# A change to a kernel

A Trainium2 kernel in Tile for eight cores. Each change is traced through the code before it is run; then its result is given, and at the end why.

## The reference

~~~python
import numpy as np
import jax
import jax.numpy as jnp
def _softmax(x, axis=-1):
    return jax.nn.softmax(x, axis=axis)
def _gelu(x):
    return jax.nn.gelu(x, approximate=True)
def _silu(x):
    return jax.nn.silu(x)
def _sigmoid(x):
    return jax.nn.sigmoid(x)
def _layernorm(x, axis=-1, eps=1e-05):
    m = jnp.mean(x, axis=axis, keepdims=True)
    v = jnp.var(x, axis=axis, keepdims=True)
    return (x - m) / jnp.sqrt(v + eps)
def _scatter_add(tgt, idx, src, axis=0):
    return tgt.at[idx].add(src)
def _segment_sum(src, seg, n):
    return jax.ops.segment_sum(src, seg, n)
kernel_name = 'mk_adaln_ffn_d1_seqx_r2_7ba202'
def setup_float32(seed: int=0):
    np.random.seed(seed)
    _w = jnp.asarray
    def _rec_inputs():
        import jax
        import jax.numpy as jnp
        _rk = jax.random.key(0)
        x = -0.0002071 + 1 * jax.random.normal(jax.random.fold_in(_rk, 1), (8, 512, 512), jnp.float32)
        _lenS = 512 - jax.random.randint(jax.random.fold_in(_rk, 7), (8,), 0, max(1, 512 // 4) + 1, jnp.int32)
        _lenS2 = 512 - jax.random.randint(jax.random.fold_in(_rk, 8), (8,), 0, max(1, 512 // 4) + 1, jnp.int32)
        cond_8 = jax.random.uniform(jax.random.fold_in(_rk, 11), (8, 8), jnp.float32, 0.0, 0.983423)
        return (x, cond_8)
    x, cond_8 = _rec_inputs()
    def _L0_cond_setup():
        import jax, jax.numpy as jnp
        import numpy as np
        R = 16
        ALPHA = 32.0
        SCALING = ALPHA / R
        key = jax.random.key(0)
        ks = jax.random.split(key, 6)
        B, T, C, O, E = (16, 750, 512, 512, 8)
        x = jax.random.normal(ks[0], (B, T, C), dtype=jnp.float32)
        w = jax.random.uniform(ks[1], (B, E), dtype=jnp.float32)
        W_base = jax.random.normal(ks[2], (O, C), dtype=jnp.float32) * 0.02
        b_base = jax.random.normal(ks[3], (O,), dtype=jnp.float32) * 0.02
        As = jax.random.normal(ks[4], (E, R, C), dtype=jnp.float32) * 0.02
        Bs = jax.random.normal(ks[5], (E, O, R), dtype=jnp.float32) * 0.02
        return {'x': x, 'w': w, 'W_base': W_base, 'b_base': b_base, 'As': As, 'Bs': Bs}
    _L0_cond_all = _L0_cond_setup()
    _L0_cond_in = {k: v for k, v in _L0_cond_all.items() if k in ('W_base', 'b_base', 'As', 'Bs')}
    del _L0_cond_all
    def _L0_ffn_setup():
        import jax, jax.numpy as jnp
        import numpy as np
        D_MODEL = 512
        D_FF = 2048
        N_EXPERTS = 8
        D_EXPERT = D_FF // N_EXPERTS
        TOP_K = 2
        LB_WEIGHT = 0.01
        B, S = (4, 1024)
        def _top_k_softmax(logits, k):
            vals, _ = jax.lax.top_k(logits, k)
            thresh = vals[..., -1:]
            masked = jnp.where(logits >= thresh, logits, -jnp.inf)
            return jax.nn.softmax(masked, axis=-1)
        key = jax.random.key(0)
        ks = jax.random.split(key, 8)
        x = jax.random.normal(ks[0], (B, S, D_MODEL), dtype=jnp.float32)
        w1 = jax.random.normal(ks[1], (N_EXPERTS, D_MODEL, D_EXPERT), dtype=jnp.float32) * (1.0 / np.sqrt(D_MODEL))
        b1 = jnp.zeros((N_EXPERTS, D_EXPERT), dtype=jnp.float32)
        w2 = jax.random.normal(ks[2], (N_EXPERTS, D_EXPERT, D_MODEL), dtype=jnp.float32) * (1.0 / np.sqrt(D_EXPERT))
        b2 = jnp.zeros((N_EXPERTS, D_MODEL), dtype=jnp.float32)
        centroids = jax.random.normal(ks[3], (N_EXPERTS, D_MODEL), dtype=jnp.float32) * 0.02
        w_route = jax.random.normal(ks[4], (N_EXPERTS, D_MODEL), dtype=jnp.float32) * (1.0 / np.sqrt(D_MODEL))
        return {'x': x, 'w1': w1, 'b1': b1, 'w2': w2, 'b2': b2, 'centroids': centroids, 'w_route': w_route}
    _L0_ffn_all = _L0_ffn_setup()
    _L0_ffn_in = {k: v for k, v in _L0_ffn_all.items() if k in ('w1', 'b1', 'w2', 'b2', 'centroids', 'w_route')}
    del _L0_ffn_all
    return {'x': x, 'cond_8': cond_8, 'L0_cond_W_base': _L0_cond_in['W_base'], 'L0_cond_b_base': _L0_cond_in['b_base'], 'L0_cond_As': _L0_cond_in['As'], 'L0_cond_Bs': _L0_cond_in['Bs'], 'L0_ffn_w1': _L0_ffn_in['w1'], 'L0_ffn_b1': _L0_ffn_in['b1'], 'L0_ffn_w2': _L0_ffn_in['w2'], 'L0_ffn_b2': _L0_ffn_in['b2'], 'L0_ffn_centroids': _L0_ffn_in['centroids'], 'L0_ffn_w_route': _L0_ffn_in['w_route']}
def reference_float32(x, cond_8, L0_cond_W_base, L0_cond_b_base, L0_cond_As, L0_cond_Bs, L0_ffn_w1, L0_ffn_b1, L0_ffn_w2, L0_ffn_b2, L0_ffn_centroids, L0_ffn_w_route):
    import jax
    import jax.numpy as jnp
    def _L0_cond_ref(x, w, W_base, b_base, As, Bs):
        import jax, jax.numpy as jnp
        import numpy as np
        R = 16
        ALPHA = 32.0
        SCALING = ALPHA / R
        out = jnp.einsum('btc,oc->bto', x, W_base) + b_base
        h = jnp.einsum('btc,erc->bter', x, As)
        lora = jnp.einsum('bter,eor,be->bto', h, Bs, w)
        return out + lora * SCALING
    def _L0_ffn_ref(x, w1, b1, w2, b2, centroids, w_route):
        import jax, jax.numpy as jnp
        import numpy as np
        D_MODEL = 512
        D_FF = 2048
        N_EXPERTS = 8
        D_EXPERT = D_FF // N_EXPERTS
        TOP_K = 2
        LB_WEIGHT = 0.01
        B, S = (4, 1024)
        def _top_k_softmax(logits, k):
            vals, _ = jax.lax.top_k(logits, k)
            thresh = vals[..., -1:]
            masked = jnp.where(logits >= thresh, logits, -jnp.inf)
            return jax.nn.softmax(masked, axis=-1)
        eps = 1e-12
        x_norm = x / jnp.maximum(jnp.linalg.norm(x, axis=-1, keepdims=True), eps)
        c_norm = centroids / jnp.maximum(jnp.linalg.norm(centroids, axis=-1, keepdims=True), eps)
        cos_scores = jnp.einsum('bsd,ed->bse', x_norm, c_norm)
        route_scores = jnp.einsum('bsd,ed->bse', x, w_route)
        logits = cos_scores + route_scores
        gates = _top_k_softmax(logits, TOP_K)
        h = jax.nn.gelu(jnp.einsum('bsd,edh->bseh', x, w1) + b1, approximate=False)
        expert_out = jnp.einsum('bseh,ehd->bsed', h, w2) + b2
        out = jnp.einsum('bse,bsed->bsd', gates, expert_out)
        return out
    x = x + _L0_ffn_ref(_L0_cond_ref(x, cond_8, L0_cond_W_base, L0_cond_b_base, L0_cond_As, L0_cond_Bs), L0_ffn_w1, L0_ffn_b1, L0_ffn_w2, L0_ffn_b2, L0_ffn_centroids, L0_ffn_w_route)
    return x
_drawn_inputs = setup_float32
def setup_float32(seed=0):
    import zlib
    import numpy as np
    out = dict(_drawn_inputs(seed))
    spreads = {'L0_ffn_b1': (0.0, 0.1), 'L0_ffn_b2': (0.0, 0.1)}
    factors = {}
    for name, (base, spread) in spreads.items():
        noise = np.random.default_rng([zlib.crc32(name.encode()), seed]).standard_normal(out[name].shape)
        drawn = base * np.exp(spread * noise) if base else spread * noise
        out[name] = jnp.asarray(drawn.astype(out[name].dtype))
    for name, factor in factors.items():
        out[name] = (out[name] * factor).astype(out[name].dtype)
    return out
def setup_inputs():
    return {k: jnp.asarray(v).astype(jnp.bfloat16) for k, v in setup_float32(0).items()}
def reference(**inputs):
    out = reference_float32(**{k: v.astype(jnp.float32) for k, v in inputs.items()})
    return jax.tree.map(lambda v: v.astype(jnp.bfloat16), out)
~~~

## The kernel

This version passes the check below.

~~~python
import concourse.bass as bass
from concourse import mybir
from concourse.libnrt import (
    PhysicalAddress,
    get_dma_mask_from_physical,
    logical_to_physical_core_id,
)
BF = mybir.dt.bfloat16
F32 = mybir.dt.float32
ALU = mybir.AluOpType
ACT = mybir.ActivationFunctionType
AX = mybir.AxisListType
def input_shard_spec():
    c = ("core_a", "core_b", "hbm")
    return {"x": (c, None, None), "cond_8": (c, None)}
def kernel(tc, ins, outs):
    nc = tc.nc
    out = outs[0]
    x_d = ins["x"]
    cond_d = ins["cond_8"]
    MT = mybir.EngineType
    with (
        tc.sbuf_pool(name="const", bufs=1) as cp,
        tc.tile_pool(name="dram", bufs=1, space=bass.MemoryType.DRAM) as dp,
        tc.psum_pool(name="psa", bufs=5) as psa,
        tc.psum_pool(name="pso", bufs=2) as pso,
        tc.psum_pool(name="pss", bufs=1) as pss,
    ):
        order = tc.manual_schedule(engines={MT.PE, MT.Activation, MT.DVE, MT.Pool, MT.SP})
        order.__enter__()
        x_sb = cp.tile([128, 4, 512], BF, name="x_sb")
        w_sb = cp.tile([128, 4, 512], BF, name="w_sb")
        a_sb = cp.tile([128, 512], BF, name="a_sb")
        b_sb = cp.tile([128, 8, 64], BF, name="b_sb")
        sm_sb = cp.tile([20, 128], BF, name="sm_sb")
        rw_sb = cp.tile([16, 512], BF, name="rw_sb")
        b2_sb = cp.tile([128, 512], BF, name="b2_sb")
        wc_sb = cp.tile([128, 1], BF, name="wc_sb")
        w1_sb = [cp.tile([128, 4, 256], BF, name=f"w1_{e}") for e in range(8)]
        w2_sb = [cp.tile([128, 2, 512], BF, name=f"w2_{e}") for e in range(8)]
        wview = ins["L0_cond_W_base"].rearrange("(k p) c -> p k c", p=128)
        xview = x_d[0].rearrange("(k p) c -> p k c", p=128)
        w1view = ins["L0_ffn_w1"].rearrange("e (k p) h -> e p k h", p=128)
        w2view = ins["L0_ffn_w2"].rearrange("e (k p) d -> e p k d", p=128)
        with nc.allow_non_contiguous_dma(reason="short runs of the low-rank factor"):
            nc.sync.dma_start(
                out=b_sb[:], in_=ins["L0_cond_Bs"].rearrange("e (p j) r -> p e (j r)", j=4)
            )
            nc.sync.dma_start(out=x_sb[:, 0:2], in_=xview[:, 0:2])
            nc.scalar.dma_start(
                out=wc_sb[:], in_=cond_d[0].unsqueeze(1).unsqueeze(2).to_broadcast([8, 16, 1])
            )
        nc.sync.dma_start(out=w_sb[:, 0:2], in_=wview[:, 0:2])
        nc.scalar.dma_start(out=sm_sb[0:4, :], in_=ins["L0_cond_b_base"].rearrange("(k p) -> k p", p=128))
        nc.sync.dma_start(out=a_sb[:], in_=ins["L0_cond_As"].rearrange("e r c -> (e r) c"))
        nc.sync.dma_start(out=w_sb[:, 2:4], in_=wview[:, 2:4])
        nc.sync.dma_start(out=x_sb[:, 2:4], in_=xview[:, 2:4])
        for e in range(8):
            nc.sync.dma_start(out=w1_sb[e][:], in_=w1view[e])
        for e in range(8):
            nc.sync.dma_start(out=w2_sb[e][:], in_=w2view[e])
        zero = cp.tile([128, 512], BF, name="zero")
        nc.vector.memset(zero[:], 0.0)
        warm = cp.tile([128, 1], BF, name="warm")
        nc.scalar.activation(warm[:], zero[:, 0:1], ACT.Gelu)
        ident = cp.tile([128, 128], BF, name="ident")
        nc.vector.memset(ident[:], 1.0)
        nc.gpsimd.affine_select(
            out=ident[:], in_=ident[:], pattern=[[-1, 128]], base=0, channel_multiplier=1,
            compare_op=ALU.is_equal, fill=0.0,
        )
        nc.vector.memset(b2_sb[:], 0.0)
        gT = cp.tile([128, 512], BF, name="gT")
        nc.vector.memset(gT[:], 0.0)
        mh = cp.tile([128, 4], F32, name="mh")
        nc.gpsimd.memset(mh[:], -0.5)
        ones = cp.tile([128, 1], BF, name="ones")
        nc.vector.memset(ones[:], 1.0)
        nc.gpsimd.dma_start(out=sm_sb[4:20, :], in_=ins["L0_ffn_b1"].rearrange("e (k p) -> (e k) p", p=128))
        nc.gpsimd.dma_start(out=rw_sb[0:8, :], in_=ins["L0_ffn_centroids"][:, :])
        nc.gpsimd.dma_start(out=rw_sb[8:16, :], in_=ins["L0_ffn_w_route"][:, :])
        nc.gpsimd.dma_start(out=b2_sb[0:8], in_=ins["L0_ffn_b2"][:, :])
        z_ps = pso.tile([128, 512], F32, name="z_ps", tag="o")
        for _ in range(6):
            nc.tensor.matmul(z_ps[:], lhsT=zero[:, 0:128], rhs=zero[:], start=True, stop=True)
        wc2 = cp.tile([128, 1], F32, name="wc2")
        nc.vector.tensor_scalar(wc2[:], wc_sb[:], 2.0, None, op0=ALU.mult)
        bt = cp.tile([128, 512], BF, name="bt")
        def btrans():
            bt_ps = psa.tile([128, 4, 128], BF, name="bt_ps", tag="a")
            bp = cp.tile([128, 4, 8, 16], BF, name="bp")
            nc.vector.tensor_copy(bp[:], b_sb.rearrange("p e (j r) -> p j e r", j=4))
            for j in range(4):
                nc.tensor.transpose(bt_ps[:, j], bp[:, j].rearrange("p e r -> p (e r)"), ident[:])
            btv = bt.rearrange("q (p j) -> q j p", j=4)
            nc.vector.tensor_scalar(btv[:, :, 0:64], bt_ps[:, :, 0:64], wc2[:], None, op0=ALU.mult)
            nc.scalar.activation(btv[:, :, 64:128], bt_ps[:, :, 64:128], ACT.Copy, scale=wc2[:])
        sm_c = cp.tile([128, 20], F32, name="sm_c")
        def bias_columns():
            sm_ps = pss.tile([128, 20], BF, name="sm_ps", tag="s")
            nc.tensor.transpose(sm_ps[:], sm_sb[:], ident[0:20, 0:20])
            nc.vector.tensor_copy(sm_c[:], sm_ps[:])
        weT = cp.tile([128, 4, 512], BF, name="weT")
        we = {}
        def weff_base(half):
            for c2 in range(2):
                we_ps = psa.tile([128, 2, 256], F32, name="we_ps", tag="a")
                we[half, c2] = we_ps
                for ci in range(2):
                    cs = slice((2 * c2 + ci) * 128, (2 * c2 + ci + 1) * 128)
                    for ki in range(2):
                        nc.tensor.matmul(
                            we_ps[:, ci, ki * 128:(ki + 1) * 128], lhsT=w_sb[:, 2 * half + ki, cs], rhs=ident[:],
                            start=(ci == 0 and ki == 0), stop=False,
                        )
        def weff_lora(half):
            for c2 in range(2):
                we_ps = we[half, c2]
                for ci in range(2):
                    cs = slice((2 * c2 + ci) * 128, (2 * c2 + ci + 1) * 128)
                    nc.tensor.matmul(
                        we_ps[:, ci], lhsT=a_sb[:, cs], rhs=bt[:, half * 256:(half + 1) * 256],
                        start=False, stop=(ci == 1),
                    )
                dst = weT[:, 2 * c2:2 * c2 + 2, half * 256:(half + 1) * 256]
                if c2:
                    nc.scalar.copy(dst, we_ps[:])
                else:
                    nc.vector.tensor_copy(dst, we_ps[:])
        xT = cp.tile([128, 4, 512], BF, name="xT")
        def xpose(q):
            for c2 in range(2):
                xt_ps = psa.tile([128, 2, 256], BF, name="xt_ps", tag="a")
                for ci in range(2):
                    for k in range(2):
                        nc.tensor.transpose(
                            xt_ps[:, ci, k * 128:(k + 1) * 128],
                            x_sb[:, 2 * q + k, (2 * c2 + ci) * 128:(2 * c2 + ci + 1) * 128], ident[:],
                        )
                dst = xT[:, 2 * c2:2 * c2 + 2, q * 256:(q + 1) * 256]
                if c2:
                    nc.scalar.copy(dst, xt_ps[:])
                else:
                    nc.vector.tensor_copy(dst, xt_ps[:])
        yT = cp.tile([128, 4, 512], BF, name="yT")
        sq = cp.tile([128, 4, 512], BF, name="sq")
        s2 = cp.tile([128, 2, 512], BF, name="s2")
        s1 = cp.tile([128, 512], BF, name="s1")
        def ymat(q, ocs):
            qs = slice(q * 256, (q + 1) * 256)
            for oc in ocs:
                y_ps = psa.tile([128, 256], F32, name="y_ps", tag="a")
                for cc in range(4):
                    nc.tensor.matmul(
                        y_ps[:], lhsT=weT[:, cc, oc * 128:(oc + 1) * 128], rhs=xT[:, cc, qs],
                        start=(cc == 0), stop=(cc == 3),
                    )
                if oc % 2:
                    nc.scalar.activation(yT[:, oc, qs], y_ps[:], ACT.Identity, bias=sm_c[:, oc:oc + 1])
                else:
                    nc.vector.tensor_scalar(yT[:, oc, qs], y_ps[:], sm_c[:, oc:oc + 1], None, op0=ALU.add)
        def squares(q):
            qs = slice(q * 256, (q + 1) * 256)
            nc.vector.tensor_tensor(sq[:, :, qs], yT[:, :, qs], yT[:, :, qs], op=ALU.mult)
            nc.vector.tensor_tensor(s2[:, :, qs], sq[:, 0:2, qs], sq[:, 2:4, qs], op=ALU.add)
            nc.vector.tensor_tensor(s1[:, qs], s2[:, 0, qs], s2[:, 1, qs], op=ALU.add)
        h = [cp.tile([128, 2, 512], BF, name=f"h{e}") for e in range(8)]
        def stage1(e, lo, hi):
            for hh in range(2):
                h_ps = psa.tile([128, hi - lo], F32, name="h_ps", tag="a")
                for oc in range(4):
                    nc.tensor.matmul(
                        h_ps[:], lhsT=w1_sb[e][:, oc, hh * 128:(hh + 1) * 128], rhs=yT[:, oc, lo:hi],
                        start=(oc == 0), stop=(oc == 3),
                    )
                nc.scalar.activation(
                    h[e][:, hh, lo:hi], h_ps[:], ACT.Gelu, bias=sm_c[:, 4 + 2 * e + hh:5 + 2 * e + hh]
                )
        btrans()
        xpose(0)
        weff_base(0)
        weff_lora(0)
        bias_columns()
        weff_base(1)
        ymat(0, (0,))
        weff_lora(1)
        ymat(0, (1,))
        xpose(1)
        sq16 = cp.tile([16, 512], F32, name="sq16")
        css = cp.tile([16, 1], F32, name="css")
        nc.scalar.activation(sq16[0:8, :], rw_sb[0:8, :], ACT.Square, accum_out=css[0:8, :])
        nc.gpsimd.tensor_scalar(css[0:8, :], css[0:8, :], 1e-24, None, op0=ALU.max)
        nc.gpsimd.tensor_tensor(css[0:8, :], css[0:8, :], mh[0:8, 0:1], op=ALU.pow)
        ymat(0, (2, 3))
        ymat(1, (0, 1))
        nc.vector.tensor_scalar(rw_sb[0:8, :], rw_sb[0:8, :], css[0:8, :], None, op0=ALU.mult)
        squares(0)
        ymat(1, (2, 3))
        rw_ps = pss.tile([128, 4, 16], BF, name="rw_ps", tag="s")
        for k in range(4):
            nc.tensor.transpose(rw_ps[:, k, :], rw_sb[:, k * 128:(k + 1) * 128], ident[0:16, 0:16])
        rwT = cp.tile([128, 4, 16], BF, name="rwT")
        nc.vector.tensor_copy(rwT[:], rw_ps[:])
        squares(1)
        stage1(0, 0, 256)
        stage1(1, 0, 256)
        lg_ps = pss.tile([128, 4, 17], F32, name="lg_ps", tag="s")
        for t in range(4):
            ts = slice(t * 128, (t + 1) * 128)
            for oc in range(4):
                nc.tensor.matmul(lg_ps[:, t, 0:16], lhsT=yT[:, oc, ts], rhs=rwT[:, oc], start=(oc == 0), stop=(oc == 3))
            nc.tensor.matmul(lg_ps[:, t, 16:17], lhsT=s1[:, ts], rhs=ones[:], start=True, stop=True)
        rn = cp.tile([128, 4, 1], F32, name="rn")
        nc.vector.tensor_scalar(rn[:], lg_ps[:, :, 16:17], 1e-24, None, op0=ALU.max)
        nc.gpsimd.tensor_tensor(rn[:, :, 0], rn[:, :, 0], mh[:], op=ALU.pow)
        lg = cp.tile([128, 4, 8], F32, name="lg")
        nc.vector.tensor_tensor(lg[:], lg_ps[:, :, 0:8], rn[:].to_broadcast([128, 4, 8]), op=ALU.mult)
        nc.vector.tensor_tensor(lg[:], lg[:], lg_ps[:, :, 8:16], op=ALU.add)
        srt = cp.tile([128, 4, 8], F32, name="srt")
        for t in range(4):
            nc.vector.max(srt[:, t, :], lg[:, t, :])
        dl = cp.tile([128, 4, 8], F32, name="dl")
        nc.vector.tensor_tensor(dl[:], lg[:], srt[:, :, 0:1].to_broadcast([128, 4, 8]), op=ALU.subtract)
        mk = cp.tile([128, 4, 8], F32, name="mk")
        nc.vector.tensor_tensor(mk[:], lg[:], srt[:, :, 1:2].to_broadcast([128, 4, 8]), op=ALU.is_ge)
        stage1(2, 0, 256)
        stage1(3, 0, 256)
        th = cp.tile([128, 4, 8], F32, name="th")
        nc.scalar.activation(th[:], dl[:], ACT.Tanh, scale=0.5)
        den = cp.tile([128, 4, 8], F32, name="den")
        nc.vector.tensor_scalar(den[:], th[:], -1.0, 1.0, op0=ALU.mult, op1=ALU.add)
        nc.vector.reciprocal(den[:], den[:])
        nc.vector.tensor_tensor(mk[:], mk[:], den[:], op=ALU.mult)
        ex = cp.tile([128, 4, 8], F32, name="ex")
        nc.vector.scalar_tensor_tensor(out=ex[:], in0=th[:], scalar=1.0, in1=mk[:], op0=ALU.add, op1=ALU.mult)
        sm = cp.tile([128, 4, 1], F32, name="sm")
        nc.vector.tensor_reduce(sm[:], ex[:], axis=AX.X, op=ALU.add)
        nc.vector.reciprocal(sm[:], sm[:])
        gate_b = cp.tile([128, 4, 8], BF, name="gate_b")
        nc.vector.tensor_tensor(gate_b[:], ex[:], sm[:].to_broadcast([128, 4, 8]), op=ALU.mult)
        for e in range(4, 7):
            stage1(e, 0, 256)
        gT_ps = pss.tile([8, 4, 128], BF, name="gT_ps", tag="s")
        for t in range(4):
            nc.tensor.transpose(gT_ps[:, t, :], gate_b[:, t, :], ident[:])
        nc.vector.tensor_copy(gT[0:8, :], gT_ps.rearrange("e t p -> e (t p)"))
        g_dram = dp.tile([8, 512], BF, name="g_dram")
        nc.sync.dma_start(out=g_dram[:], in_=gT[0:8, :])
        gb = cp.tile([128, 8, 512], BF, name="gb")
        for q in range(2):
            nc.sync.dma_start(
                out=gb[:, :, q * 256:(q + 1) * 256],
                in_=g_dram[:, q * 256:(q + 1) * 256].unsqueeze(0).to_broadcast([128, 8, 256]),
            )
        hg = [cp.tile([128, 2, 512], BF, name=f"hg{e}") for e in range(8)]
        def gated(q, e):
            qs = slice(q * 256, (q + 1) * 256)
            nc.vector.tensor_tensor(
                hg[e][:, :, qs], h[e][:, :, qs], gb[:, e, qs].unsqueeze(1).to_broadcast([128, 2, 256]), op=ALU.mult
            )
        pieces = [(0, 0, 512), (1, 0, 512), (2, 0, 256), (2, 256, 256), (3, 0, 128), (3, 128, 128), (3, 256, 128), (3, 384, 128)]
        stores = [(0, 0, 512), (1, 0, 512), (2, 0, 256), (2, 256, 256), (3, 0, 256), (3, 256, 256)]
        home = [next(j for j, (ts, ds, ns) in enumerate(stores) if ts == t and ds <= d < ds + ns) for t, d, n in pieces]
        ob = [cp.tile([128, n], BF, name=f"ob{j}") for j, (t, d, n) in enumerate(stores)]
        def part(i):
            t, d, n = pieces[i]
            return slice(d - stores[home[i]][1], d - stores[home[i]][1] + n)
        def stage2(i):
            t, d, n = pieces[i]
            ts = slice(t * 128, (t + 1) * 128)
            p = pso.tile([128, n], F32, name="o_ps", tag="o")
            for e in range(8):
                for hh in range(2):
                    nc.tensor.matmul(
                        p[:], lhsT=hg[e][:, hh, ts], rhs=w2_sb[e][:, hh, d:d + n],
                        start=(e == 0 and hh == 0), stop=(e == 7 and hh == 1),
                    )
                if e == 3:
                    nc.tensor.matmul(p[:], lhsT=gT[:, ts], rhs=b2_sb[:, d:d + n], start=False, stop=False)
            nc.vector.tensor_tensor(ob[home[i]][:, part(i)], p[:], x_sb[:, t, d:d + n], op=ALU.add)
        stage1(7, 0, 256)
        for e in range(6):
            stage1(e, 256, 512)
        for e in range(8):
            gated(0, e)
        stage2(0)
        for e in range(6):
            gated(1, e)
        stage2(1)
        for e in range(6, 8):
            stage1(e, 256, 512)
            gated(1, e)
        for i in range(2, len(pieces)):
            stage2(i)
        order.__exit__(None, None, None)
        last = len(pieces) - 1
        recv = [cp.tile([128, 8, n], BF, name=f"recv{j}") for j, (t, d, n) in enumerate(stores)]
        with tc.collective(
            replica_groups=[list(range(8))], shared_outs=[r[:] for r in recv], sems=len(pieces) + 1
        ) as cc:
            for arm in tc.SwitchCoreId([MT.Pool, MT.SP], n=512):
                rank = arm.logical % 8
                node = arm.node_id_4
                base = arm.logical - rank
                phys = [logical_to_physical_core_id(base + r, node, trn_type="TRN2") for r in range(8)]
                masks = [get_dma_mask_from_physical(phys[r], phys[0]) for r in range(8)]
                pops = [bin(m).count("1") for m in masks]
                if rank == 0:
                    cc.wait_entry_barrier(synchronizes=[r[:] for r in recv])
                    for j, (t, d, n) in enumerate(stores):
                        ts = slice(t * 128, (t + 1) * 128)
                        nc.sync.dma_start(out=out[0, ts, d:d + n], in_=ob[j][:])
                        for lo, hi in ((1, 4), (4, 8)) if j == home[last] else ((1, 8),):
                            for i in range(len(pieces)):
                                if home[i] == j and not (i < last and lo == 4):
                                    got = (lo, hi) if i == last else (1, 8)
                                    cc.wait_inc(
                                        cc.sems[i + (i == last and lo == 4)], sum(pops[slice(*got)]),
                                        acquire=[recv[j][:, slice(*got), part(i)]],
                                    )
                            nc.sync.dma_start(
                                out=out[lo:hi, ts, d:d + n].rearrange("r p d -> p r d"), in_=recv[j][:, lo:hi]
                            )
                else:
                    pa = PhysicalAddress.from_phys(phys[0], node_id=node)
                    for i in range(len(pieces)):
                        j = home[i]
                        cc.remote_dma(
                            recv[j][:, rank, part(i)], ob[j][:, part(i)],
                            remote_sem=cc.sems[i + (i == last and rank >= 4)],
                            pid=pa.pnc, routing_id=pa.rid, dma_engine_mask=masks[rank],
                        )
~~~

## The check

Each version is built for the chip and then run in the instruction-level simulator with its race detector on. The run must end, and the outputs must be finite and agree with the reference within bounds. A version can fail by a data race, a semaphore race, a deadlock, NaN or inf, wrong values, a read of memory that it has not written, or a refusal by the build. The simulator fills memory that was never written with NaN and refuses most reads of bytes that still belong to an earlier tile. Tile gives a tile its slot at its first write; tiles of one tag take their slots in the order in which the code first writes them, while other ready work may be reordered; a deadlock over slots is found when the kernel is built. The race detector takes semaphore waits and drains, with what follows from them, as order. Queue order serves between TensorE's matmuls and transposes, except in the row-tile case below; on another engine it does not order a compute instruction's write after an earlier compute instruction's read, whatever the distance. It also counts as data races, when nothing orders them, two engines on one PSUM bank and 32-partition quadrant, reads included; two matmuls from different row tiles of one tiling mode into one bank and quadrant; and two Pool instructions in which different Q7 cores both read or both write the same 16 partitions, the cores being counted from each operand's start partition. A wait on an engine's compute instruction covers its earlier compute instructions. Most reads of SBUF or PSUM bytes last written under another tensor's name are refused, padding included.

## Change 1, to the kernel above

~~~diff
--- before.py
+++ after.py
@@ -32,9 +32,12 @@
         w_sb = cp.tile([128, 4, 512], BF, name="w_sb")
         a_sb = cp.tile([128, 512], BF, name="a_sb")
         b_sb = cp.tile([128, 8, 64], BF, name="b_sb")
-        sm_sb = cp.tile([20, 128], BF, name="sm_sb")
+        zero = cp.tile([128, 512], BF, name="zero")
+        nc.vector.memset(zero[:], 0.0)
+        sm_sb = cp.tile([128, 128], BF, name="sm_sb")
+        nc.vector.memset(sm_sb[:], 0.0)
         rw_sb = cp.tile([16, 512], BF, name="rw_sb")
-        b2_sb = cp.tile([128, 512], BF, name="b2_sb")
+        b2_sb = cp.tile([128, 8, 512], BF, name="b2_sb")
         wc_sb = cp.tile([128, 1], BF, name="wc_sb")
         w1_sb = [cp.tile([128, 4, 256], BF, name=f"w1_{e}") for e in range(8)]
         w2_sb = [cp.tile([128, 2, 512], BF, name=f"w2_{e}") for e in range(8)]
@@ -57,10 +60,11 @@
         nc.sync.dma_start(out=x_sb[:, 2:4], in_=xview[:, 2:4])
         for e in range(8):
             nc.sync.dma_start(out=w1_sb[e][:], in_=w1view[e])
+        nc.sync.dma_start(
+            out=b2_sb[:], in_=ins["L0_ffn_b2"][:, :].unsqueeze(0).to_broadcast([128, 8, 512])
+        )
         for e in range(8):
             nc.sync.dma_start(out=w2_sb[e][:], in_=w2view[e])
-        zero = cp.tile([128, 512], BF, name="zero")
-        nc.vector.memset(zero[:], 0.0)
         warm = cp.tile([128, 1], BF, name="warm")
         nc.scalar.activation(warm[:], zero[:, 0:1], ACT.Gelu)
         ident = cp.tile([128, 128], BF, name="ident")
@@ -69,8 +73,9 @@
             out=ident[:], in_=ident[:], pattern=[[-1, 128]], base=0, channel_multiplier=1,
             compare_op=ALU.is_equal, fill=0.0,
         )
-        nc.vector.memset(b2_sb[:], 0.0)
-        gT = cp.tile([128, 512], BF, name="gT")
+        b2_rows = cp.tile([128, 512], BF, name="b2_rows")
+        nc.vector.memset(b2_rows[:], 0.0)
+        gT = cp.tile([128, 128], BF, name="gT")
         nc.vector.memset(gT[:], 0.0)
         mh = cp.tile([128, 4], F32, name="mh")
         nc.gpsimd.memset(mh[:], -0.5)
@@ -78,8 +83,8 @@
         nc.vector.memset(ones[:], 1.0)
         nc.gpsimd.dma_start(out=sm_sb[4:20, :], in_=ins["L0_ffn_b1"].rearrange("e (k p) -> (e k) p", p=128))
         nc.gpsimd.dma_start(out=rw_sb[0:8, :], in_=ins["L0_ffn_centroids"][:, :])
+        nc.gpsimd.dma_start(out=b2_rows[24:32, :], in_=ins["L0_ffn_b2"][:, :])
         nc.gpsimd.dma_start(out=rw_sb[8:16, :], in_=ins["L0_ffn_w_route"][:, :])
-        nc.gpsimd.dma_start(out=b2_sb[0:8], in_=ins["L0_ffn_b2"][:, :])
         z_ps = pso.tile([128, 512], F32, name="z_ps", tag="o")
         for _ in range(6):
             nc.tensor.matmul(z_ps[:], lhsT=zero[:, 0:128], rhs=zero[:], start=True, stop=True)
@@ -97,9 +102,9 @@
             nc.scalar.activation(btv[:, :, 64:128], bt_ps[:, :, 64:128], ACT.Copy, scale=wc2[:])
         sm_c = cp.tile([128, 20], F32, name="sm_c")
         def bias_columns():
-            sm_ps = pss.tile([128, 20], BF, name="sm_ps", tag="s")
-            nc.tensor.transpose(sm_ps[:], sm_sb[:], ident[0:20, 0:20])
-            nc.vector.tensor_copy(sm_c[:], sm_ps[:])
+            sm_ps = pss.tile([128, 128], BF, name="sm_ps", tag="s")
+            nc.tensor.transpose(sm_ps[:], sm_sb[:], ident[:])
+            nc.vector.tensor_copy(sm_c[:], sm_ps[:, 0:20])
         weT = cp.tile([128, 4, 512], BF, name="weT")
         we = {}
         def weff_base(half):
@@ -238,25 +243,35 @@
         nc.vector.reciprocal(sm[:], sm[:])
         gate_b = cp.tile([128, 4, 8], BF, name="gate_b")
         nc.vector.tensor_tensor(gate_b[:], ex[:], sm[:].to_broadcast([128, 4, 8]), op=ALU.mult)
+        gate = cp.tile([128, 4, 8], F32, name="gate")
+        nc.vector.tensor_tensor(gate[:], ex[:], sm[:].to_broadcast([128, 4, 8]), op=ALU.mult)
+        acc = [cp.tile([128, 512], F32, name=f"acc{t}") for t in range(3)]
+        def bias2(t, es):
+            for e in es:
+                nc.vector.scalar_tensor_tensor(
+                    out=acc[t][:], in0=b2_sb[:, e], scalar=gate[:, t, e:e + 1],
+                    in1=acc[t][:] if e else x_sb[:, t], op0=ALU.mult, op1=ALU.add,
+                )
         for e in range(4, 7):
             stage1(e, 0, 256)
-        gT_ps = pss.tile([8, 4, 128], BF, name="gT_ps", tag="s")
-        for t in range(4):
-            nc.tensor.transpose(gT_ps[:, t, :], gate_b[:, t, :], ident[:])
-        nc.vector.tensor_copy(gT[0:8, :], gT_ps.rearrange("e t p -> e (t p)"))
-        g_dram = dp.tile([8, 512], BF, name="g_dram")
-        nc.sync.dma_start(out=g_dram[:], in_=gT[0:8, :])
-        gb = cp.tile([128, 8, 512], BF, name="gb")
+        gT_ps = pss.tile([32, 128], BF, name="gT_ps", tag="s")
+        nc.tensor.transpose(gT_ps[:], gate_b[:].rearrange("p t e -> p (t e)"), ident[:])
+        nc.vector.tensor_copy(gT[0:32, :], gT_ps[:])
+        g_dram = dp.tile([4, 8, 128], BF, name="g_dram")
+        nc.sync.dma_start(out=g_dram[:].rearrange("t e p -> (t e) p"), in_=gT[0:32, :])
+        gb = cp.tile([128, 4, 8, 128], BF, name="gb")
         for q in range(2):
             nc.sync.dma_start(
-                out=gb[:, :, q * 256:(q + 1) * 256],
-                in_=g_dram[:, q * 256:(q + 1) * 256].unsqueeze(0).to_broadcast([128, 8, 256]),
+                out=gb[:, 2 * q:2 * q + 2],
+                in_=g_dram[2 * q:2 * q + 2].unsqueeze(0).to_broadcast([128, 2, 8, 128]),
             )
         hg = [cp.tile([128, 2, 512], BF, name=f"hg{e}") for e in range(8)]
         def gated(q, e):
             qs = slice(q * 256, (q + 1) * 256)
             nc.vector.tensor_tensor(
-                hg[e][:, :, qs], h[e][:, :, qs], gb[:, e, qs].unsqueeze(1).to_broadcast([128, 2, 256]), op=ALU.mult
+                hg[e][:, :, qs].rearrange("p h (t k) -> p h t k", t=2),
+                h[e][:, :, qs].rearrange("p h (t k) -> p h t k", t=2),
+                gb[:, 2 * q:2 * q + 2, e].unsqueeze(1).to_broadcast([128, 2, 2, 128]), op=ALU.mult,
             )
         pieces = [(0, 0, 512), (1, 0, 512), (2, 0, 256), (2, 256, 256), (3, 0, 128), (3, 128, 128), (3, 256, 128), (3, 384, 128)]
         stores = [(0, 0, 512), (1, 0, 512), (2, 0, 256), (2, 256, 256), (3, 0, 256), (3, 256, 256)]
@@ -275,21 +290,27 @@
                         p[:], lhsT=hg[e][:, hh, ts], rhs=w2_sb[e][:, hh, d:d + n],
                         start=(e == 0 and hh == 0), stop=(e == 7 and hh == 1),
                     )
-                if e == 3:
-                    nc.tensor.matmul(p[:], lhsT=gT[:, ts], rhs=b2_sb[:, d:d + n], start=False, stop=False)
-            nc.vector.tensor_tensor(ob[home[i]][:, part(i)], p[:], x_sb[:, t, d:d + n], op=ALU.add)
+                if t == 3 and e == 3:
+                    nc.tensor.matmul(p[:], lhsT=gT[:], rhs=b2_rows[:, d:d + n], start=False, stop=False)
+            nc.vector.tensor_tensor(ob[home[i]][:, part(i)], p[:], acc[t][:, d:d + n] if t < 3 else x_sb[:, 3, d:d + n], op=ALU.add)
+        bias2(0, range(8))
+        bias2(1, range(3))
         stage1(7, 0, 256)
         for e in range(6):
             stage1(e, 256, 512)
         for e in range(8):
             gated(0, e)
+        bias2(1, range(3, 8))
         stage2(0)
         for e in range(6):
             gated(1, e)
+        bias2(2, range(0, 3))
         stage2(1)
         for e in range(6, 8):
             stage1(e, 256, 512)
             gated(1, e)
+            bias2(2, range(2 * e - 9, 2 * e - 7))
+        bias2(2, (7,))
         for i in range(2, len(pieces)):
             stage2(i)
         order.__exit__(None, None, None)
~~~

### Trace

1. The hunks in order.
 - Hunk 1: `zero` is created and memset earlier; `sm_sb` grows from [20,128] to [128,128] and is memset to 0; `b2_sb` becomes [128,8,512] BF.
 - Hunk 2: one broadcast load of `L0_ffn_b2` into `b2_sb` on the sync queue, between the w1 and w2 loads; the old `zero` lines go.
 - Hunk 3: new `b2_rows` [128,512] takes the old memset; `gT` shrinks to [128,128].
 - Hunk 4: a Pool-queue DMA fills `b2_rows[24:32]`; the old `b2_sb[0:8]` load goes.
 - Hunk 5: `sm_ps` becomes [128,128] BF, tag "s"; 20 columns are copied out.
 - Hunk 6: new `gate` (F32), `acc0..2` (F32, 2 KiB each) and `bias2`; one transpose to `gT_ps` [32,128], tag "s"; `g_dram` is [4,8,128], `gb` is [128,4,8,128]; `gated` gains a dimension.
 - Hunk 7: the bias matmul runs only for t == 3; the final add takes `acc[t]` for t < 3; `bias2` calls are spread through the DVE stream.

2. `sm_sb`. Its writers are the DVE memset of all 128 rows, the ACT-queue DMA into `sm_sb[0:4, :]` and the Pool-queue DMA into `sm_sb[4:20, :]`. Could the memset land after a DMA and erase biases? The memset comes first in the code, all three write one tile, and Tile turns the write-after-write into a semaphore wait. Rows 20 to 127 stay zero. Does the DVE reach this memset without waiting on ACT or Pool? Only the `zero` memset stands before it, and that waits for nothing.

3. `nc.tensor.transpose(sm_ps[:], sm_sb[:], ident[:])`. K = 128, 128 columns, output 128 BF elements or 256 bytes of one bank, same dtype as the input. All 128 rows are written. The Trainium skill's PSUM page says a 2-byte transpose writes pairs of slots as words; a unit-step run of 128 is even and starts at the bank's start, so each element lands at its own address. `sm_ps[:, 0:20]` then gives 4 base-bias columns and 16 b1 columns, which is what `sm_c` held before. Closed.

4. `zero` is memset before `warm` and the `z_ps` matmuls read it. Closed.

5. `b2_sb`. The source is [8,512] viewed as [1,8,512] and broadcast to [128,8,512]; the destination is [128,8,512] with partition as dim 0 and a contiguous row of 4096 elements. The repeat is on the source side only, so no destination element is named twice. Is there still a writer conflict? The old memset and the `b2_sb[0:8]` load are both gone, so this DMA is the only writer, and `bias2` is the only reader. The load waits on no other instruction's data.

6. `b2_rows`. The DVE memset covers [128,512], then the Pool DMA writes rows 24 to 31, ordered as in step 2. Pool issues it between the two `rw_sb` loads; its wait is on a DVE memset that precedes any DVE work depending on Pool's later instructions. DVE's `rw_sb` scaling and `lg` work come much later. No cycle.

7. Gate transpose. `gate_b[:].rearrange("p t e -> p (t e)")` is [128,32], contiguous. The output is [32,128], row t*8+e. Rows for t = 3 are 24 to 31, exactly the rows that `b2_rows` fills. The copy `gT[0:32, :]` follows the memset of all of `gT`, on the same engine with a tracked dependency. Rows 32 to 127 are zero in both operands; rows 0 to 23 of `gT` are finite gates against zero rows. So the matmul gives sum over e of gate[3,e]·b2[e,d], with M = 128 tokens of tile 3.

8. Does the tag "s" slot order hold? First writes run sm_ps, rw_ps, lg_ps, gT_ps with one slot. The last `lg_ps` reader is the DVE add of `lg_ps[:, :, 8:16]`, which is before any need for gT_ps. The DVE copy of `gT_ps` is coded before every `bias2` call, so nothing later stands in front of it. PSUM stays at 5 + 2 + 1 = 8 banks.

9. `g_dram`. The write is [32,128] on both sides: row t*8+e of DRAM is `g_dram[t, e, :]`. The read for q = 0 takes t = 0,1 into `gb[:, 0:2]`, for q = 1 t = 2,3 into `gb[:, 2:4]`. Shapes [128,2,8,128] match. The reads depend on the tracked write of the same DRAM tile, so Tile waits for its completion. Each gb element is written once.

10. `gated(q, e)`. For q = 1, e = 5: `gb[:, 2:4, 5]` is [128,2,128], steps 1024 and 1; unsqueezed and broadcast it is [128,2,2,128] with steps 0, 1024, 1. h and hg have steps 512, 128, 1. Is a third free dimension legal for `tensor_tensor`? The Trainium skill's page on scalar operands names its layout three 3-D patterns, and the SBUF page keeps the partition count outside the step/count pairs, so three free dimensions fit. Values: token t*128+k takes gate[t,e,k], both halves hh alike. For q = 0 columns 0:256 are tokens of t = 0,1. Right.

11. `bias2`. First trip t = 0, e = 0: out acc0 = b2[0]·gate[:,0,0] + x_sb[:,0]; x is token p of tile 0 on partition p, and gate's partition is also the token. Trip e = 4: acc0 = b2[4]·gate + acc0, in place element by element. Trip e = 7 completes it. The conditional binds as `in1 = (acc if e else x)`, so no unwritten acc is read. Each step reads the previous step's output on one engine. The skill's VectorE page warns that the drain does not make that safe, but Tile tracks acc as read-after-write and emits the wait. Operands all start at partition 0, SBUF, F32 pointer scalar: no quadrant mismatch and no two PSUM inputs.

12. Coverage of e. t = 0: `range(8)`. t = 1: 0..2, then 3..7, before `stage2(1)`. t = 2: 0..2; at e = 6 `range(3, 5)`; at e = 7 `range(5, 7)`; then 7. All eight, each once, before `stage2(2)` and `stage2(3)`. The inner `e` of `bias2` is local, so the outer loop variable is untouched.

13. `stage2`. For t = 0, 1, 2 each group has 16 matmuls with start at the first and stop at the last. For t = 3, pieces 4 to 7 add the bias matmul at e == 3 with start=False into an open group; `gT[:]` is [128,128] and rhs is [128,128]. The add uses p in PSUM and one SBUF operand: `acc[t]` for t < 3, `x_sb[:, 3]` for t = 3. Bias and residual appear once each everywhere.

14. Could the new DVE work close a cycle with PE? `bias2` waits only on DVE results and on DMAs (`b2_sb`, `x_sb`). DVE reaches add(0) after gated(0, 0..7), which need h from ACT and gb; PE runs the `stage1` matmuls for those h before `stage2(0)`. gated(1, 6) needs h6 from a `stage1` that PE runs after `stage2(1)`, which takes the second "o" slot and needs only gated(0). add(1) is issued before gated(1, 6). `stage2(2)` needs the slot of piece 0, freed by add(0). No cycle.

15. SBUF growth is about 14 KiB on a total of roughly 150 KiB with `recv`, far below the limit. `pieces`, `stores`, `ob` and the collective's counts are unaltered.

16. Nothing followed to a failure. The riskiest new access is the in-place acc chain read by the final add; Tile's dependency on acc closes it, with `bias2(2, (7,))` coded before the last loop. Next is the three-dimensional `gated` operand, closed by the 3-D layout. The forecast is a pass.

Verdict before the run: it passes the check (chance of passing: 88 in 100).

### Result

The version passed the check.

## Why change 1 passed

A near version gave wrong values:

~~~text
AssertionError: relative error 2.023336e-02 > 2e-2
assert 0.02023336174196344 < 0.02
~~~

From that version to this one:

~~~diff
--- before.py
+++ after.py
@@ -310,5 +310,5 @@
             stage1(e, 256, 512)
             gated(1, e)
-            bias2(2, range(3 * e - 15, 3 * e - 15 + 2))
+            bias2(2, range(2 * e - 9, 2 * e - 7))
         bias2(2, (7,))
         for i in range(2, len(pieces)):
~~~

The easiest place to break was the hand-split expert sum of tile 2, built by four `bias2(2, ...)` calls from three call sites, one of them in a loop of two trips. The line that keeps it right is `bias2(2, range(2 * e - 9, 2 * e - 7))`. At e = 6 it gives experts 3 and 4, at e = 7 experts 5 and 6. With `range(0, 3)` before it and `bias2(2, (7,))` after it, each of the eight experts enters `acc[2]` once. The rule comes from the reference: `expert_out` adds `b2` per expert, and `gates` weights each expert once.

The near version had `range(3 * e - 15, 3 * e - 15 + 2)`. At e = 6 that is also 3 and 4, but at e = 7 it is 6 and 7. Expert 5 is then left out and expert 7 is added twice. For tile 2, `acc[2]` is off by gate 7 times `b2[7]` minus gate 5 times `b2[5]`, which is nonzero only for tokens whose top two include expert 5 or 7. No access is unordered and nothing is unwritten, so only the comparison can object: the message gives 0.02023336174196344 against a bound of 0.02. One of four token tiles carries the error, and the check is exceeded narrowly.

The trace in hindsight. The forecast was right. Step 12 decided it: it lists tile 2 as 0 to 2, `range(3, 5)`, `range(5, 7)`, then 7, which is the very count that the near version breaks. Recounted, the growth in step 15 is 7168 + 1024 - 768 + 128 + 6144 = 13,696 bytes per partition. Step 10 rests on taking the skill's three 3-D patterns as the layout of this `tensor_tensor`; the accepted build settles that the operand is allowed there. The pass also settles the slot and queue cycles doubted in steps 8 and 14 for the checker. Step 16 ranked the in-place chain as the riskiest access, while the near run shows the expert ranges to be the tender spot. Behaviour on a chip: not run.

To carry over. When a change splits an accumulation over experts into ranges computed from a loop variable, write out the indices of every call for every trip and check that each expert occurs exactly once, since a skipped and a doubled term give only slightly wrong values.
